# A change to a kernel

A Trainium2 kernel in raw Bass. Each change is traced through the code before it is run; then its result is given, and at the end why.

## The inputs

From the reference program:

~~~python
kernel_name = 'mk_adaln_attn_ffn_d2_seqx_r8_f1a274'
~~~

The reference program's inputs, by name, type and shape:

~~~text
x: float32 [4, 256, 256]
fside_BxSxS_0: float32 [4, 256, 256]
cond_512: float32 [4, 64]
L0_cond_w: float32 [256]
L0_cond_u: float32 [256]
L0_attn_Wq: float32 [256, 256]
L0_attn_Wk: float32 [256, 256]
L0_attn_Wv: float32 [256, 256]
L0_attn_Wo: float32 [256, 256]
L0_cond2_w: float32 [256]
L0_cond2_u: float32 [256]
L0_ffn_w1: float32 [1024, 256]
L0_ffn_g1: float32 [256]
L0_ffn_w2: float32 [1024, 256]
L0_ffn_g2: float32 [256]
L0_ffn_w3: float32 [256, 1024]
L0_ffn_g3: float32 [1024]
L1_cond_w: float32 [256]
L1_cond_u: float32 [256]
L1_attn_in_proj_w: float32 [1344, 256]
L1_attn_conv_w: float32 [768, 4]
L1_attn_conv_b: float32 [768]
L1_attn_dt_bias: float32 [64]
L1_attn_A_log: float32 [64]
L1_attn_D: float32 [64]
L1_attn_norm_w: float32 [512]
L1_attn_out_proj_w: float32 [256, 512]
L1_cond2_w: float32 [256]
L1_cond2_u: float32 [256]
L1_ffn_w_gate: float32 [8, 256]
L1_ffn_w1: float32 [8, 704, 256]
L1_ffn_w2: float32 [8, 256, 704]
L1_ffn_w3: float32 [8, 704, 256]
~~~

## The kernel

This version passes the check below. Parts that the changes do not touch are left out, as marked.

~~~python
import concourse.bass as bass
from concourse import mybir
from contextlib import ExitStack
from math import exp
P = 128
B, T, D = 4, 256, 256
N = B * T
CT = D // P
NT = N // P
HALF = 512
NCH = N // HALF
NH, HD = 16, 16
VW = 2 * HD
G4 = NH // 4
H = 1024
HT = H // P
# ... lines 17 to 31 left out
MAGIC = 1.5 * 2.0 ** 23
def build(nc, a, arow, ypair, out):
    F = mybir.dt.float32
    BF = mybir.dt.bfloat16
# ... lines 36 to 39 left out
    X = mybir.AxisListType.X
    with ExitStack() as ctx:
        def sb(name, shape, dt=F):
            return ctx.enter_context(nc.sbuf_tensor(name, shape, dt))
        def sem(name):
            return ctx.enter_context(nc.semaphore(name))
        ARENA = 30 * 1024
        arena_at = (nc.sbuf_base + 31) // 32 * 32
        arena = sb("arena", [P, ARENA])
        K = 1024
# ... lines 50 to 53 left out
        A = sb("A", [P, CT, N])
        R = sb("R", [P, 4, NCH, CT * HALF])
        ident = sb("ident", [P, P])
        identb = sb("identb", [P, P], BF)
        ones = sb("ones", [P, P])
# ... lines 59 to 86 left out
        wabs = sb("wabs", [P, 3])
        wsc = sb("wsc", [P, 3])
# ... lines 89 to 98 stand in the diff
        sums = [arena[:, w:w + K] for w in range(8 * K, 13 * K, K)]
        tiny = sb("tiny", [P, 2])
        dmats = [sb(f"dmat{i}", [P, N]) for i in range(2)]
        wter = arena[:, 27 * K:30 * K].bitcast(BF).rearrange("p (w n) -> p w n", w=3)
        def by_half(o):
            return arena[:, o * K:(o + 2) * K].rearrange("p (c a n) -> p c a n", c=NCH, a=CT)
        qT, kT = [by_half(13), R[:, 0].rearrange("p c (a n) -> p c a n", a=CT)], by_half(15)
# ... lines 106 to 136 stand in the diff
        def wide(o):
            return arena[:, o:o + 2 * K].rearrange("p (h t) -> p h t", h=SH)
# ... lines 139 to 146 left out
        def pair(o, n):
# ... lines 148 to 163 left out
        rows = arena[:, o:o + NT * D].rearrange("p (i n) -> p i n", i=NT)
# ... lines 165 to 173 left out
        sl = [arena[:, o + 768 * i:o + 768 * (i + 1)] for i in range(2)]
# ... lines 175 to 214 left out
        PS = ctx.enter_context(nc.psum_tensor("PS", [P, 8, HALF], F))
        PSB = PS[:, :, :].rearrange("p b n -> p (b n)")
        def bank(i, n=HALF):
            return PS[:, i, 0:n]
        ld = {k: sem("ld_" + k) for k in ("x", "f", "const", "small", "ffn", "attn", "ssd", "gb", "route")}
# ... lines 220 to 223 left out
        st_row = sem("st_row")
        st_y = sem("st_y")
# ... lines 226 to 238 stand in the diff
            def done(ins, name=own):
                count[name] = count.get(name, 0) + 1
                ins.then_inc(S[name], 1)
                eng.wait_ge(S[name], count[name])
# ... lines 243 to 245 left out
        def _(sp):
            def load(dst, src, group):
                sp.dma_start(dst, src).then_inc(ld[group], 16)
# ... lines 249 to 262 left out
            for n, m in (("inproj", inproj), ("outproj", outproj), ("convw", convw), ("convb", convb), ("dtb", dtb),
                         ("alog", alog), ("dskip", dskip), ("normw", normw), ("wgate", wgate), ("gtf", gtf), ("lef", lef),
                         ("cmask", cmask)):
                load(m[:], a[n], "ssd")
            for n, m in (("biota", biota), ("iop", iop), ("pcol", pcol), ("padrow", padrow), ("tcol", tcol)):
                load(m[:], a[n], "route")
# ... lines 269 to 276 stand in the diff
            sp.wait_ge(S["dve_tab"], 1)
            for b in range(BLK):
                r = b % RING
                if b >= RING:
                    sp.wait_ge(S["pe_y"], b - RING + 1)
                if b == 1:
                    sp.wait_ge(ld_xin[0], 16)
                e = sp.value_load(tab[0:1, b:b + 1], min_val=0, max_val=NE - 1)
                we = a["moe"][bass.ds(e, 1), :, :].rearrange("e p n -> (e p) n")
                sp.dma_start(ring[:, r, 0:CT * UPW], we[:, 0:CT * UPW]).then_inc(ld_ring[r], 16)
                sp.dma_start(ring[:, r, CT * UPW:EW], we[:, CT * UPW:EW]).then_inc(ld_dn[r], 16)
            sp.wait_ge(st_y, 16 * BLK)
# ... lines 289 to 293 left out
            for i in range(0, NT, 2):
                sp.wait_ge(S["dve_out"], i + 2)
                sp.dma_start(out[P * i:P * (i + 2), :].rearrange("(i p) n -> p i n", p=P), xtok[:, i:i + 2, :])\
                    .then_inc(st_out, 16)
            sp.wait_ge(st_out, 16 * NT // 2)
        @block.gpsimd
# ... lines 300 to 319 stand in the diff
                pool.tensor_tensor(stp[i % 2], dA[:, i, :].unsqueeze(2).broadcast_to([P, SH, Q]),
                                   step[:].unsqueeze(1).broadcast_to([P, SH, Q]), ALU.mult).then_inc(S["pool_stp"], 1)
            def masked_decay(i, half):
                pool.wait_ge(S["act_seg"], 4 * i + 2 * half + 2)
                pool.wait_ge(S["dve_tok"], i + 1)
                part = lm[i % 2][:, 32 * half:32 * half + 32, :]
                pool.tensor_tensor(part, part, gm[i % 2].unsqueeze(1).broadcast_to([P, 32, Q]), ALU.mult).then_inc(S["pool_m"], 1)
            pool.wait_ge(S["dve_dt"], 1)
            steps(0)
            pool.wait_ge(S["pe_gate"], NT)
# ... lines 330 to 353 left out
        def _(act):
# ... lines 355 to 364 left out
            def decay(i):
# ... lines 366 to 369 left out
                for n in range(4):
                    ct, b = divmod(n, 2)
                    sc.activation(dmats[i % 2][:, n * T:(n + 1) * T], notfirst[:], ACT.Copy,
                                  scale=dec[:, m, ct, 2 * c + b:2 * c + b + 1]).then_inc(S["act_decay"], 1)
# ... lines 374 to 377 left out
            def bonus(i):
                m, c = divmod(i, 2)
                if i:
                    act.wait_ge(S["dve_num"], i)
                for ct in range(CT):
                    cols = slice(ct * HALF, (ct + 1) * HALF)
                    sc.activation(sums[0][:, cols], fT[:, c, cols], ACT.Exp, bias=wu[:, m, 1, ct:ct + 1])\
                        .then_inc(S["act_euk"], 1)
            def reciprocal_guess(i):
                db, df = sums[4], sums[3]
                act.wait_ge(S["dve_den"], i + 1)
                done(sc.activation(db, df, ACT.Relu, bias=tiny[:, 0:1]))
                done(sc.activation(db, db, ACT.Ln, bias=tiny[:, 1:2]))
# ... lines 391 to 397 stand in the diff
                                   accum_out=wabs[:, w:w + 1]), "act_wabs")
            def sigmoid_x(m, c):
                act.wait_ge(ld["x"], 16)
                if m:
                    act.wait_ge(S["dve_x"], [0, 4, X_ATT + 4, X_FFN + 4][m] + 4 * c)
                sc.activation(A[:, :, c * HALF:(c + 1) * HALF], xT[:, :, c * HALF:(c + 1) * HALF], ACT.Sigmoid)\
                    .then_inc(S["act_sg"], 1)
# ... lines 405 to 407 left out
            for w in range(3):
                wv = R[:, 1 + w].rearrange("p c n -> p (c n)")
                sc.activation(wv, wv, ACT.Tanh, scale=winv[:, w:w + 1]).then_inc(S["act_tanh"], 1)
# ... lines 411 to 416 stand in the diff
                    act.wait_ge(S["pe_q"], CT * c + mt + 1)
                    for e in range(2):
                        sc.activation(qT[e][:, c, mt, :], bank(mt), ACT.Copy, scale=hmask[:, e:e + 1]).then_inc(S["act_q"], 1)
            def pt_copy(u):
                tt = (u // 4) % 2
                act.wait_ge(S["pe_pt"], u + 1)
                if u >= 2:
                    act.wait_ge(S["pe_z"], u - 1)
                n = 512 * (tt + 1)
                sc.activation(pt[u // 16][u % 2][:, 0:n], PSB[:, 4 * HALF:4 * HALF + n], ACT.Copy).then_inc(S["act_pt"], 1)
            def turned_sums(p):
                act.wait_ge(S["pe_r"], p + 1)
                sc.activation(rT[:, p % 2, :], PS[:, 6 + p % 2, 256:512], ACT.Copy).then_inc(S["act_rT"], 1)
            def weigh(u):
# ... lines 431 to 435 left out
                for j in range(4):
                    sc.activation(pr[u % 2][:, j, 0:n], PS[:, 2 * (u % 2) + j // 2, (j % 2) * 256:(j % 2) * 256 + n],
                                  ACT.Exp, bias=nmx[:, u % 2, j:j + 1],
                                  accum_out=esum[:, u // 2 % 2, 4 * (u % 2) + j:4 * (u % 2) + j + 1]).then_inc(S["act_exp"], 1)
# ... lines 440 to 447 left out
            for c in range(2):
                queries(c)
                for w in range(16):
# ... lines 451 to 454 left out
                    if w % 2 and w >= 3:
# ... lines 456 to 524 stand in the diff
            sc.preload_act_table_set(LN_EXP)
            done(sc.activation(anegb[:], alog[:], ACT.Exp), "act_exw")
            for k in range(XT):
                sc.activation(outproj[:, k, :], outproj[:, k, :], ACT.Copy, scale=normw[:, k:k + 1]).then_inc(S["act_opw"], 1)
# ... lines 529 to 532 left out
            sc.activation(soft, soft, ACT.Ln, bias=1.0).then_inc(S["act_sp2"], 1)
            def conv_start(n):
                act.wait_ge(S["pe_xbc"], n + 1)
                k, b = XBC_ORDER[n], XBC_BANK[n]
                done(sc.activation(xc[:, k, :], PSB[:, b * HALF:(b + 2) * HALF], ACT.Identity,
                                   scale=convw[:, k, 3:4], bias=convb[:, k:k + 1]), "act_cv")
            def decay_exp(n):
                act.wait_ge(S["pe_w"], n + 1)
                b = 1 - n % 2
                if n < NC:
                    m = Q * (n + 1)
                    dst, src = ddt[0:m, n].rearrange("p i h -> p (i h)"), PS[0:m, b, :]
                elif n == NC:
                    dst, src = es.rearrange("p c i h -> p (c i h)"), bank(b)
                else:
                    dst, src = est.rearrange("p c i h -> p (c i h)"), bank(b, 256)
# ... lines 549 to 578 left out
            def by_chunk(i):
# ... lines 580 to 582 left out
                for c in range(NC):
                    last = sc.activation(xbd[i % 2][:, :, c, :], xdt[i % 2].rearrange("p (h q) -> p h q", h=SH), ACT.Copy,
                                         scale=cmask[:, c:c + 1])
                last.then_inc(S["act_xbd"], 1)
            def turned(i):
                act.wait_ge(S["pe_t"], i + 1)
                if i >= 2:
                    act.wait_ge(S["pe_op"], i - 1)
                src = bank(2).rearrange("p (c l t) -> p l c t", c=NC, l=XT)
                sc.activation(hgT[i % 2].rearrange("p (l c t) -> p l c t", l=XT, c=NC), src, ACT.Copy)
                sc.activation(sqT[i % 2].rearrange("p (l c t) -> p l c t", l=XT, c=NC), src, ACT.Square).then_inc(S["act_hgt"], 1)
# ... lines 594 to 602 left out
            for i in range(NT):
# ... lines 604 to 619 left out
                if i == NT - 2:
                    sigmoid_x(3, 0)
                    sc.preload_act_table_set(LN_EXP)
            turned(NT - 1)
# ... lines 624 to 630 stand in the diff
                act.wait_ge(S["pe_xtok"], c + 1)
                sc.activation(xtok[:, 4 * c:4 * c + 4, :], PSB[:, (4 + 2 * c) * HALF:(6 + 2 * c) * HALF].rearrange("p (i n) -> p i n", i=4),
                              ACT.Copy).then_inc(S["act_xtok"], 1)
# ... lines 634 to 640 left out
            sc.activation(wt[:, 1, :], delta[:], ACT.Sigmoid, scale=-1.0).then_inc(S["act_xtok"], 1)
# ... lines 642 to 668 left out
        def _(dve):
# ... lines 670 to 706 left out
                    done(v.tensor_tensor(df, df, db, ALU.add), "dve_den")
# ... lines 708 to 710 left out
                    done(v.tensor_tensor(nf, nf, g, ALU.add), "dve_num")
# ... lines 712 to 720 left out
                done(v.tensor_tensor(a_, a_, R[:, m, c, :].rearrange("p (a n) -> p a n", a=CT), ALU.mult), "dve_A")
            def ternary_scales():
                dve.wait_ge(S["pe_wsum"], 1)
                done(v.tensor_scalar(wsc[:], bank(6, 3), 1.0 / (D * H), None, ALU.mult))
                done(v.tensor_scalar(winv[:], wsc[:], 1e-8, None, ALU.add))
                done(v.reciprocal(winv[:], winv[:]), "dve_winv")
                done(v.tensor_scalar(wtmp[:], wsc[:], -1.0, 1.0, ALU.mult, ALU.add))
                done(v.reciprocal(wtmp[:], wtmp[:]))
                done(v.tensor_scalar(wsc[:], wsc[:], 1.0, None, ALU.add))
                done(v.tensor_tensor(wtmp[:], wtmp[:], wsc[:], ALU.mult), "dve_ln")
# ... lines 731 to 733 left out
                    done(v.tensor_copy(kT[:, c, mt, :], bank(2 + mt)), "dve_k")
            def values(c):
                for i in range(4 * c, 4 * c + 4):
                    dve.wait_ge(S["pe_v"], i + 1)
                    done(v.tensor_copy(vv[:, i, :, 0:HD], bank(4 + i % 4, D).rearrange("p (h d) -> p h d", h=NH)), "dve_v")
            inputs(0)
            gate_step(0, 1)
# ... lines 741 to 750 stand in the diff
                dve.wait_ge(S["act_tanh"], w + 1)
                done(v.tensor_scalar(wter[:, w, :], R[:, 1 + w].rearrange("p c n -> p (c n)"), MAGIC, MAGIC,
                                     ALU.add, ALU.subtract), "dve_tern")
            dve.wait_ge(ld["const"], 6 * 16)
# ... lines 755 to 760 left out
            def add_attention(i):
                dve.wait_ge(S["pe_wo"], i + 1)
                sl = xT[:, :, i * P:(i + 1) * P]
                done(v.tensor_tensor(sl, sl, PS[:, 7, 0:256].rearrange("p (a n) -> p a n", a=CT), ALU.add), "dve_x")
# ... lines 765 to 770 left out
                done(v.tensor_tensor(zT[p // 2 % 2][:, o:o + 256], PS[:, 6 + p % 2, 0:256], rT[:, p % 2, :], ALU.mult), "dve_zn")
# ... lines 772 to 777 left out
                done(v.tensor_reduce(nmx[:, u % 2, :], src[:, :, 0:P * (tt + 1)], X, ALU.max, negate=True), "dve_max")
# ... lines 779 to 815 left out
            def add_x(psum, mt, ch, name):
                sl = xT[:, mt, ch * HALF:(ch + 1) * HALF]
# ... lines 818 to 891 stand in the diff
            dve.wait_ge(S["act_exw"], 2)
# ... lines 893 to 954 left out
            def add_out(i):
# ... lines 956 to 959 left out
                sl = xT[:, :, i * P:(i + 1) * P]
                done(v.tensor_tensor(sl, sl, t2, ALU.add), "dve_x")
# ... lines 962 to 1065 left out
        def _(pe):
            mm = nc.tensor.matmul
            def acc(dst, pairs, name=None):
                for n, (l, r) in enumerate(pairs):
                    last = mm(dst, l, r, start=(n == 0), stop=(n == len(pairs) - 1))
                if name:
                    last.then_inc(S[name], 1)
                return last
# ... lines 1074 to 1094 left out
            def scores(u):
# ... lines 1096 to 1100 left out
                ct, ch, t = g // 2, i // 4, (i % 4) * P
# ... lines 1102 to 1149 left out
            for c in range(2):
                projections(c)
                pe.wait_ge(S["act_q"], 4 * (c + 1))
                pe.wait_ge(S["dve_k"], 2 * (c + 1))
                pe.wait_ge(S["dve_v"], 4 * (c + 1))
                for w in range(18):
# ... lines 1156 to 1160 left out
                    if w >= 2:
                        values(u - 2)
# ... lines 1163 to 1233 stand in the diff
                last = acc(PS[:, 0, i * SH:(i + 1) * SH], [(A[:, kt, i * P:(i + 1) * P], inproj[:, kt, PROJ - SH:PROJ])
                                                           for kt in range(CT)])
            last.then_inc(S["pe_dt"], 1)
            def conv_in(n):
# ... lines 1238 to 1241 left out
                last.then_inc(S["pe_xbc"], 1)
# ... lines 1243 to 1423 left out
            ranks(0)
            logits(1)
# ... lines 1426 to 1434 stand in the diff
                pe.wait_ge(ld_xin[b % RING], 16 * (b // RING + 1))
                if b:
# ... lines 1437 to 1483 left out
X_ATT = NT
X_FFN = X_ATT + NT
X_SSD = X_FFN + NT
def arrange(x):
# ... lines 1488 to 1491 left out
    def pv(v):
        return np.ascontiguousarray(v.reshape(-1, P).T)
    def rows(v):
        return np.ascontiguousarray(np.broadcast_to(v, (P,) + v.shape))
# ... lines 1496 to 1502 left out
    wo = np.zeros((4, 4, VW, D), f4)
    wo[:, :, 0:HD] = x["L0_attn_Wo"].T.reshape(4, 4, HD, D)
    o["wo"] = wo.reshape(4, P, D).transpose(1, 0, 2)
# ... lines 1506 to 1512 stand in the diff
    o["convw"] = kt(x["L1_attn_conv_w"])
    o["convb"] = pv(x["L1_attn_conv_b"])
    o["dtb"] = rows(x["L1_attn_dt_bias"])
# ... lines 1516 to 1523 left out
    both = np.concatenate([w1[..., :full], w3[..., :full], w1[..., full:], w3[..., full:]], 3)
# ... lines 1525 to 1565 left out
~~~

## The check

Each version is built for the chip and then run in the instruction-level simulator with its race detector on. The run must end, and the outputs must be finite and agree with the reference within bounds. A version can fail by a data race, a semaphore race, a deadlock, NaN or inf, wrong values, a read of memory that it has not written, or a refusal by the build. The simulator fills memory that was never written with NaN and refuses most reads of bytes that still belong to an earlier tile.

## Change 1, to the kernel above

~~~diff
--- before.py
+++ after.py
@@ -89,10 +89,12 @@
         winv = sb("winv", [P, 3])
         wat = sb("wat", [P, 3])
         wtmp = sb("wtmp", [P, 3])
-        ss, root, msq, rms1 = (sb(n, [P, NT]) for n in ("ss", "root", "msq", "rms1"))
-        peak, oscale, iscale, ipeak = (sb(n, [P, 2, NT]) for n in ("peak", "oscale", "iscale", "ipeak"))
-        ss3, root3, msq3, rms3, peak3, oscale3, iscale3 = \
-            (sb(n, [P, NT]) for n in ("ss3", "root3", "msq3", "rms3", "peak3", "oscale3", "iscale3"))
+        msq, root, rms1 = (sb(n, [P, NT]) for n in ("msq", "root", "rms1"))
+        peak, den, iden, oscale = (sb(n, [P, NT, 2]) for n in ("peak", "den", "iden", "oscale"))
+        gcol, g127 = (sb(n, [P, CT, 2]) for n in ("gcol", "g127"))
+        magic, half, mhalf = (sb(n, [P, 1]) for n in ("magic", "half", "mhalf"))
+        ss3, msq3, root3, rms3, peak3, den3, oscale3, iscale3 = \
+            (sb(n, [P, NT]) for n in ("ss3", "msq3", "root3", "rms3", "peak3", "den3", "oscale3", "iscale3"))
         def halves(o):
             return arena[:, o * K:(o + 2) * K].rearrange("p (a n) -> p a n", a=CT)
         fT, fc, ek, ekv = halves(0), halves(2), halves(4), halves(6)
@@ -106,31 +108,30 @@
         zT = [arena[:, 17 * K + 512 * i:17 * K + 512 * (i + 1)] for i in range(2)]
         vv = arena[:, 18 * K:22 * K].rearrange("p (i h d) -> p i h d", i=NT, h=NH)
         pr = [arena[:, (22 + i) * K:(23 + i) * K].rearrange("p (j s) -> p j s", j=4) for i in range(2)]
-        pt = [[arena[:, 14 * K:15 * K], arena[:, 16 * K:17 * K]], [A[:, i, :] for i in range(2)]]
+        pt = [[arena[:, o * K:(o + 1) * K] for o in w] for w in ((14, 16), (13, 15))]
         wqkv = arena[:, 24 * K:25 * K + 512].rearrange("p (w k n) -> p w k n", w=3, k=CT)
         wo = arena[:, 25 * K + 512:26 * K + 512].rearrange("p (g n) -> p g n", g=4)
         nmx = sb("nmx", [P, 2, 4])
         esum = sb("esum", [P, 2, 8])
         rinv = sb("rinv", [P, 2, 8])
         rT = sb("rT", [P, 2, 256])
-        gb = arena[:, 0:2 * D + H]
-        FO = 2 * D + H
+        gb = arena[:, 0:H]
+        diagg = arena[:, K:K + 2 * CT * P].rearrange("p (a l n) -> p a l n", a=CT, l=2)
+        FO = K + 2 * CT * P
         def ffn(k, words=K):
             return arena[:, FO + k:FO + k + words]
-        atok = [ffn(c * K).rearrange("p (i n) -> p i n", i=4) for c in range(2)]
-        zz = [[ffn((2 + 2 * c + l) * K).rearrange("p (i n) -> p i n", i=4) for l in range(2)] for c in range(2)]
-        zs = [[ffn((o + l) * K).rearrange("p (i n) -> p i n", i=4) for l in range(2)] for o in (6, 12)]
-        xqb = [[ffn(8 * K + 512 * (2 * c + l), 512).bitcast(BF).rearrange("p (i n) -> p i n", i=4) for l in range(2)]
-               for c in range(2)]
-        xqT = [ffn((10 + l) * K).bitcast(BF).rearrange("p (a n) -> p a n", a=CT) for l in range(2)]
-        z3 = ffn(12 * K, 8 * K).rearrange("p (i n) -> p i n", i=NT)
-        hh = [ffn((20 + i) * K) for i in range(2)]
-        sw = [ffn(22 * K + 512 * i, 512) for i in range(2)]
-        sq3 = ffn(23 * K)
-        y3 = [ffn((2 + i) * K) for i in range(2)]
-        hqT = [ffn(4 * K + 512 * i, 512).bitcast(BF).rearrange("p (k n) -> p k n", k=HT) for i in range(2)]
-        hq = [ffn(24 * K + 512 * i, 512).bitcast(BF) for i in range(2)]
-        otok = [ffn(25 * K + 256 * i, 256) for i in range(2)]
+        def two(o, n):
+            return [ffn(o + n * i, n) for i in range(2)]
+        sqf = [ffn(c * K).rearrange("p (a n) -> p a n", a=CT) for c in range(2)]
+        yq = [ffn((2 + l) * K).rearrange("p (a n) -> p a n", a=CT) for l in range(2)]
+        xqT = [ffn((4 + l) * K).bitcast(BF).rearrange("p (a n) -> p a n", a=CT) for l in range(2)]
+        hh, sw = two(6 * K, K), two(8 * K, 512)
+        sq3 = ffn(9 * K)
+        z3 = [ffn((10 + i) * K) for i in range(4)]
+        y3 = two(14 * K, K)
+        hq = [w.bitcast(BF) for w in two(16 * K, 512)]
+        hqT = [w.bitcast(BF).rearrange("p (k n) -> p k n", k=HT) for w in two(17 * K, 512)]
+        otok = two(18 * K, 256)
         sg = R[:, 0:2].rearrange("p m c n -> p (m c n)").rearrange("p (i n) -> p i n", i=NT)
         xc = arena[:, 6 * K + 512:12 * K + 512].rearrange("p (a n) -> p a n", a=6)
         spent = inproj[:].rearrange("p a n -> p (a n)")
@@ -226,13 +227,13 @@
         st_out = sem("st_out")
         NAMES = """dve_self act_self pool_self pe_cond act_cond dve_fmin act_euk dve_fc dve_den act_guess dve_R dve_scan
             act_wabs act_ek pe_wsum dve_winv act_tanh dve_tern act_exw act_atanh dve_ln act_sg dve_A pe_q pe_k pe_v
-            act_q dve_k dve_v pe_sc dve_max act_exp pe_pt act_pt pe_z dve_zn pe_wo dve_x pe_at act_atok pool_z2
-            act_ss dve_var act_sqrt dve_scale pool_zs dve_xq pe_xqt act_xqt pe_h act_sw dve_h act_ss3 pool_z3
-            dve_var3 act_sqrt3 dve_scale3 act_y3 dve_hq pe_hqt act_hqt pe_o act_o pe_ot pe_gate act_gate pe_xbc
+            act_q dve_k dve_v pe_sc dve_max act_exp pe_pt act_pt pe_z dve_zn pe_wo dve_x pe_at act_atok dve_xq pe_h
+            act_sw dve_h act_ss3 pool_z3 dve_scale3 act_y3 dve_hq pe_hqt pe_o act_o pe_ot pe_gate act_gate pe_xbc
             act_cv dve_cv act_xc pe_dt dve_dtx act_sp2 dve_dt pe_tok dve_tok pool_stp pe_seg act_seg pool_m pe_yd
             pe_yo dve_hg act_opw pe_op pe_lg dve_mask pe_rank dve_tab pe_xtok act_xtok pe_xbt act_xbt act_si dve_hb
             pe_y act_y dve_tokv pe_ids dve_gid dve_out pe_up pe_w act_w dve_xdt dve_xw pe_s act_s act_xbd pe_t
-            act_hgt act_rs dve_dec act_decay pool_pad dve_rinv pe_r act_rT dve_num""".split()
+            act_hgt act_rs dve_dec act_decay pool_pad dve_rinv pe_r act_rT dve_num act_sq dve_hqt dve_iden dve_msq
+            dve_peak pe_rows pe_ss pool_diag pool_osc pool_osc3 pool_root pool_root3""".split()
         S = {n: sem(n) for n in NAMES}
         def chained(eng, own):
             count = {}
@@ -269,8 +270,9 @@
             sp.wait_ge(S["dve_R"], 8)
             sp.wait_ge(S["act_euk"], 16)
             load(gb, a["gb"], "gb")
+            load(gcol[:], a["gcol"], "gb")
             for c in range(2):
-                sp.wait_ge(S["act_atok"], c + 3)
+                sp.wait_ge(S["act_atok"], c + 1)
                 sp.dma_start(arow[512 * c:512 * (c + 1), :].rearrange("(i p) n -> p i n", p=P), rows[:, 4 * c:4 * c + 4, :])\
                     .then_inc(st_row, 16)
             sp.wait_ge(S["pe_op"], NT)
@@ -300,20 +302,53 @@
         def _(pool):
             done = chained(pool, "pool_self")
             pool.memset(vv[:, :, :, HD:VW], 0.0).then_inc(S["pool_pad"], 1)
-            pool.wait_ge(ld["gb"], 16)
-            def per_token(w, c, n):
-                return w[:, c * 4:(c + 1) * 4].unsqueeze(2).broadcast_to([P, 4, n])
-            for c in range(2):
-                pool.wait_ge(S["act_atok"], c + 1)
-                pool.tensor_tensor(zz[c][1], atok[c], gb[:, D:2 * D].unsqueeze(1).broadcast_to([P, 4, D]), ALU.mult)\
-                    .then_inc(S["pool_z2"], 1)
-            pool.wait_ge(S["dve_scale"], 1)
-            pool.wait_ge(S["pool_z2"], 2)
-            for c in range(2):
-                pool.tensor_tensor(zs[c][1], zz[c][1], per_token(iscale[:, 1, :], c, D), ALU.mult).then_inc(S["pool_zs"], 1)
+            done(pool.memset(half[:], 0.5))
+            done(pool.memset(mhalf[:], -0.5))
+            pool.wait_ge(ld["gb"], 32)
+            pool.wait_ge(ld["const"], 6 * 16)
+            for ct in range(CT):
+                for l in range(2):
+                    last = pool.tensor_scalar(diagg[:, ct, l, :], ident[:], gcol[:, ct, l:l + 1], None, ALU.mult)
+            last.then_inc(S["pool_diag"], 1)
+            def roots(c):
+                t = slice(4 * c, 4 * c + 4)
+                pool.wait_ge(S["dve_msq"], c + 1)
+                pool.tensor_tensor(root[:, t], msq[:, t], half[:].broadcast_to([P, 4]), ALU.pow).then_inc(S["pool_root"], 1)
+                done(pool.tensor_tensor(rms1[:, t], msq[:, t], mhalf[:].broadcast_to([P, 4]), ALU.pow))
+            def out_scales(c):
+                t, four = slice(4 * c, 4 * c + 4), [P, 4, 2]
+                pool.wait_ge(S["dve_den"], 8 + c + 1)
+                done(pool.tensor_tensor(oscale[:, t, :], den[:, t, :], rms1[:, t].unsqueeze(2).broadcast_to(four), ALU.mult))
+                pool.tensor_tensor(oscale[:, t, :], oscale[:, t, :], wat[:, 0:2].unsqueeze(1).broadcast_to(four), ALU.mult)\
+                    .then_inc(S["pool_osc"], 1)
+            def weighted(i):
+                pool.wait_ge(S["dve_h"], 2 * i + 2)
+                if i >= 4:
+                    pool.wait_ge(S["act_y3"], i - 3)
+                pool.tensor_tensor(z3[i % 4], hh[i % 2], gb, ALU.mult).then_inc(S["pool_z3"], 1)
+            def roots3(p):
+                t = slice(2 * p, 2 * p + 2)
+                pool.wait_ge(S["act_ss3"], 2 * p + 2)
+                done(pool.tensor_scalar(msq3[:, t], ss3[:, t], 1.0 / H, 1e-8, ALU.mult, ALU.add))
+                pool.tensor_tensor(root3[:, t], msq3[:, t], half[:].broadcast_to([P, 2]), ALU.pow).then_inc(S["pool_root3"], 1)
+                done(pool.tensor_tensor(rms3[:, t], msq3[:, t], mhalf[:].broadcast_to([P, 2]), ALU.pow))
+                done(pool.tensor_scalar(rms3[:, t], rms3[:, t], wat[:, 2:3], None, ALU.mult))
+            def out_scales3(p):
+                t = slice(2 * p, 2 * p + 2)
+                pool.wait_ge(S["dve_scale3"], p + 1)
+                pool.tensor_tensor(oscale3[:, t], den3[:, t], rms3[:, t], ALU.mult).then_inc(S["pool_osc3"], 1)
+            roots(0)
+            roots(1)
+            out_scales(0)
+            out_scales(1)
             for i in range(NT):
-                pool.wait_ge(S["dve_h"], 2 * i + 2)
-                pool.tensor_tensor(z3[:, i, :], hh[i % 2], gb[:, 2 * D:2 * D + H], ALU.mult).then_inc(S["pool_z3"], 1)
+                weighted(i)
+                if i >= 2 and i % 2 == 0:
+                    roots3(i // 2 - 1)
+                if i >= 3 and i % 2:
+                    out_scales3(i // 2 - 1)
+            roots3(NT // 2 - 1)
+            out_scales3(NT // 2 - 1)
             def steps(i):
                 if i >= 2:
                     pool.wait_ge(S["pe_seg"], 4 * (i - 1))
@@ -391,7 +426,6 @@
                 sc.activation(db, db, ACT.Exp, scale=-1.0).then_inc(S["act_guess"], 1)
             bonus(0)
             reciprocal_guess(0)
-            bonus(1)
             act.wait_ge(ld["ffn"], 48)
             for w in range(3):
                 done(sc.activation(A[:].rearrange("p a n -> p (a n)"), R[:, 1 + w].rearrange("p c n -> p (c n)"), ACT.Abs,
@@ -411,6 +445,7 @@
             sc.preload_act_table_set(LN_EXP)
             act.wait_ge(S["dve_ln"], 1)
             sc.activation(wat[:], wtmp[:], ACT.Ln).then_inc(S["act_atanh"], 1)
+            bonus(1)
             act.wait_ge(ld["attn"], 48)
             def queries(c):
                 for mt in range(CT):
@@ -456,69 +491,55 @@
                         turned_sums(u // 2 - 1)
                     if u + 4 * c < 7 * FRAME:
                         gate_part(u + 4 * c)
+                if c:
+                    sc.preload_act_table(ACT.Sigmoid)
                 pt_copy(16 * c + 15)
+                if c:
+                    sigmoid_x(1, 0)
                 turned_sums(8 * c + 7)
                 if c == 0:
                     for n in range(16, 20):
                         gate_part(n)
-            act.wait_ge(S["pe_z"], 32)
-            def turned(c):
-                for l in range(2):
-                    act.wait_ge(S["pe_xqt"], 2 * c + l + 1)
-                    sc.activation(xqT[l][:, :, c * HALF:(c + 1) * HALF],
-                                  PS[:, 6 - 2 * c + l, :].bitcast(BF).rearrange("p (a n) -> p a n", a=CT), ACT.Copy)\
-                        .then_inc(S["act_xqt"], 1)
-            def hidden(k):
-                act.wait_ge(S["pe_h"], k + 1)
-                if k >= 2:
-                    act.wait_ge(S["dve_h"], k - 1)
-                sc.activation(sw[k % 2], bank(2 * (k % 2)), ACT.Silu, scale=oscale[:, 0, k // 2:k // 2 + 1])\
-                    .then_inc(S["act_sw"], 1)
-            sigmoid_x(1, 0)
             sigmoid_x(1, 1)
+            sc.preload_act_table(ACT.Silu)
             for c in range(2):
-                act.wait_ge(S["pe_at"], c + 1)
-                n = (6 - 2 * c) * HALF
-                done(sc.activation(atok[c].rearrange("p i n -> p (i n)"), PSB[:, n:n + 2 * HALF], ACT.Copy), "act_atok")
-                for i in range(4):
-                    done(sc.activation(hh[0][:, 0:D], atok[c][:, i, :], ACT.Square, accum_out=ss[:, 4 * c + i:4 * c + i + 1]),
-                         "act_ss")
-            act.wait_ge(S["dve_var"], 1)
-            sc.activation(root[:], msq[:], ACT.Sqrt).then_inc(S["act_sqrt"], 1)
-            turned(0)
-            turned(1)
-            for s in range(2 * NT):
+                act.wait_ge(S["dve_A"], 3 + c)
+                sc.activation(sqf[c], A[:, :, c * HALF:(c + 1) * HALF], ACT.Square).then_inc(S["act_sq"], 1)
+            def silu(i):
+                act.wait_ge(S["pool_osc"], i // 4 + 1)
+                for k in (2 * i, 2 * i + 1):
+                    act.wait_ge(S["pe_h"], k + 1)
+                    if k >= 2:
+                        act.wait_ge(S["dve_h"], k - 1)
+                    sc.activation(sw[k % 2], bank(2 * (k % 2)), ACT.Silu, scale=oscale[:, i, 0:1]).then_inc(S["act_sw"], 1)
+            def squares(i):
+                act.wait_ge(S["dve_h"], 2 * i + 2)
+                done(sc.activation(sq3, hh[i % 2], ACT.Square, accum_out=ss3[:, i:i + 1]), "act_ss3")
+            def scaled(i):
+                act.wait_ge(S["dve_scale3"], i // 2 + 1)
+                if i >= 2:
+                    act.wait_ge(S["dve_hq"], i - 1)
+                sc.activation(y3[i % 2], z3[i % 4], ACT.Identity, scale=iscale3[:, i:i + 1], bias=magic[:])\
+                    .then_inc(S["act_y3"], 1)
+            def out_rows(i):
+                act.wait_ge(S["pe_o"], i + 1)
+                act.wait_ge(S["pool_osc3"], i // 2 + 1)
+                if i >= 2:
+                    act.wait_ge(S["pe_ot"], i - 1)
+                sc.activation(otok[i % 2], PS[:, 4, 256 * (i % 2):256 * (i % 2) + D], ACT.Copy, scale=oscale3[:, i:i + 1])\
+                    .then_inc(S["act_o"], 1)
+            for s in range(NT + 6):
                 if s < NT:
-                    hidden(2 * s)
-                    hidden(2 * s + 1)
-                if 1 <= s <= NT:
-                    i = s - 1
-                    act.wait_ge(S["dve_h"], 2 * i + 2)
-                    done(sc.activation(sq3, hh[i % 2], ACT.Square, accum_out=ss3[:, i:i + 1]), "act_ss3")
-                if s in (4, 8):
-                    c = s // 4 - 1
-                    act.wait_ge(S["dve_var3"], c + 1)
-                    sc.activation(root3[:, 4 * c:4 * c + 4], msq3[:, 4 * c:4 * c + 4], ACT.Sqrt).then_inc(S["act_sqrt3"], 1)
-                if 0 <= s - 7 < NT:
-                    i = s - 7
-                    act.wait_ge(S["pe_o"], i + 1)
-                    if i >= 2:
-                        act.wait_ge(S["pe_ot"], i - 1)
-                    sc.activation(otok[i % 2], bank(4, D), ACT.Copy, scale=oscale3[:, i:i + 1]).then_inc(S["act_o"], 1)
-                if 0 <= s - 6 < NT:
-                    i = s - 6
-                    act.wait_ge(S["pe_hqt"], i + 1)
-                    if i >= 2:
-                        act.wait_ge(S["pe_o"], i - 1)
-                    sc.activation(hqT[i % 2], PS[:, 6 + i % 2, :].bitcast(BF).rearrange("p (k n) -> p k n", k=HT),
-                                  ACT.Copy).then_inc(S["act_hqt"], 1)
-                if 0 <= s - 4 < NT:
-                    i = s - 4
-                    act.wait_ge(S["dve_scale3"], i // 4 + 1)
-                    if i >= 2:
-                        act.wait_ge(S["dve_hq"], i - 1)
-                    sc.activation(y3[i % 2], z3[:, i, :], ACT.Copy, scale=iscale3[:, i:i + 1]).then_inc(S["act_y3"], 1)
-                if s == 12:
+                    silu(s)
+                if 0 <= s - 6:
+                    out_rows(s - 6)
+                if 0 <= s - 1 < NT:
+                    squares(s - 1)
+                if s == NT:
+                    sc.preload_act_table(ACT.Sigmoid)
+                if 0 <= s - 3 < NT:
+                    scaled(s - 3)
+                if s == 11:
                     sigmoid_x(2, 0)
             sigmoid_x(2, 1)
             act.wait_ge(ld["ssd"], 12 * 16)
@@ -624,7 +645,7 @@
             inverse_root(NT - 1)
             sc.preload_act_table(ACT.Sigmoid)
             def token_rows(c):
-                act.wait_ge(S["pe_at"], c + 3)
+                act.wait_ge(S["pe_at"], c + 5)
                 sc.activation(rows[:, 4 * c:4 * c + 4, :], PSB[:, (4 + 2 * c) * HALF:(6 + 2 * c) * HALF].rearrange("p (i n) -> p i n", i=4),
                               ACT.Copy).then_inc(S["act_atok"], 1)
             def token_x(c):
@@ -741,10 +762,10 @@
             gate_step(0, 0)
             gate_step(0, 2)
             gate_step(0, 3)
-            ternary_scales()
             gate_step(0, 5)
             gate_step(0, 6)
             gate(0, 0)
+            ternary_scales()
             inputs(1)
             gate_step(1, 1)
             def ternary(w):
@@ -818,74 +839,90 @@
                 done(v.tensor_tensor(sl, sl, psum, ALU.add), name)
             dve.wait_ge(S["act_atanh"], 1)
             done(v.tensor_scalar(wat[:], wat[:], 0.5 / 127.0, None, ALU.mult))
+            dve.wait_ge(ld["gb"], 32)
+            done(v.tensor_scalar(g127[:], gcol[:], 127.0, None, ALU.mult))
+            done(v.memset(magic[:], MAGIC))
             gate(1, 0)
             gate(1, 1)
-            dve.wait_ge(ld["gb"], 16)
-            def round_clip(dst, w, name):
-                done(v.tensor_scalar(w, w, 127.0, -128.0, ALU.min, ALU.max))
-                done(v.tensor_scalar(dst, w, MAGIC, MAGIC, ALU.add, ALU.subtract), name)
-            for c in range(2):
-                dve.wait_ge(S["act_atok"], c + 1)
-                done(v.tensor_tensor(zz[c][0], atok[c], gb[:, 0:D].unsqueeze(1).broadcast_to([P, 4, D]), ALU.mult))
-                done(v.tensor_reduce(peak[:, 0, 4 * c:4 * c + 4], zz[c][0], X, ALU.max, apply_absolute_value=True))
-            dve.wait_ge(S["act_ss"], NT)
-            done(v.tensor_scalar(msq[:], ss[:], 1.0 / D, 1e-8, ALU.mult, ALU.add), "dve_var")
-            for c in range(2):
-                dve.wait_ge(S["pool_z2"], c + 1)
-                done(v.tensor_reduce(peak[:, 1, 4 * c:4 * c + 4], zz[c][1], X, ALU.max, apply_absolute_value=True))
-            pair = [P, 2, NT]
-            dve.wait_ge(S["act_sqrt"], 1)
-            done(v.reciprocal(rms1[:], root[:]))
-            r1 = rms1[:].unsqueeze(1).broadcast_to(pair)
-            done(v.tensor_tensor(peak[:], peak[:], r1, ALU.mult))
-            done(v.tensor_scalar(peak[:], peak[:], 1e-4, None, ALU.max))
-            done(v.reciprocal(ipeak[:], peak[:]))
-            done(v.scalar_tensor_tensor(iscale[:], ipeak[:], 127.0, r1, ALU.mult, ALU.mult), "dve_scale")
-            done(v.tensor_tensor(oscale[:], peak[:], wat[:, 0:2].unsqueeze(2).broadcast_to(pair), ALU.mult))
-            for c in range(2):
-                done(v.tensor_tensor(zs[c][0], zz[c][0], iscale[:, 0, 4 * c:4 * c + 4].unsqueeze(2).broadcast_to([P, 4, D]),
-                                     ALU.mult))
+            def peaks(p):
+                dve.wait_ge(S["pe_at"], p + 1)
+                b = 2 * (p % 2)
+                done(v.tensor_reduce(peak[:, 2 * p:2 * p + 2, :], PS[:, b:b + 2, :].rearrange("p i (l n) -> p i l n", l=2), X,
+                                     ALU.max, apply_absolute_value=True), "dve_peak")
+            def mean_squares(c):
+                dve.wait_ge(S["pe_ss"], c + 1)
+                done(v.tensor_scalar(msq[:, 4 * c:4 * c + 4], PS[:, 4, 4 * c:4 * c + 4], 1.0 / D, 1e-8, ALU.mult, ALU.add), "dve_msq")
+            def denominators(c):
+                t = slice(4 * c, 4 * c + 4)
+                dve.wait_ge(S["pool_root"], c + 1)
+                done(v.scalar_tensor_tensor(den[:, t, :], root[:, t].unsqueeze(2).broadcast_to([P, 4, 2]), 1e-4, peak[:, t, :],
+                                            ALU.mult, ALU.max), "dve_den")
+                done(v.reciprocal(iden[:, t, :], den[:, t, :]), "dve_iden")
+            def quantised(c):
+                cols = slice(c * HALF, (c + 1) * HALF)
+                dve.wait_ge(S["pe_rows"], c + 1)
                 for l in range(2):
-                    if l == 1:
-                        dve.wait_ge(S["pool_zs"], c + 1)
-                    round_clip(xqb[c][l], zs[c][l], "dve_xq")
+                    for ct in range(CT):
+                        done(v.scalar_tensor_tensor(yq[l][:, ct, :], A[:, ct, cols], g127[:, ct, l:l + 1],
+                                                    bank((5 + l, 7 - 3 * l)[c]), ALU.mult, ALU.mult))
+                    done(v.tensor_scalar(xqT[l][:, :, cols], yq[l], MAGIC, MAGIC, ALU.add, ALU.subtract), "dve_xq")
+            peaks(0)
+            peaks(1)
+            mean_squares(0)
+            peaks(2)
+            denominators(0)
+            peaks(3)
+            mean_squares(1)
+            quantised(0)
+            denominators(1)
+            quantised(1)
             def add_tok(i):
                 dve.wait_ge(S["pe_ot"], i + 1)
                 sl = xT[:, :, i * P:(i + 1) * P]
-                done(v.tensor_tensor(sl, sl, PS[:, 5, 0:256].rearrange("p (a n) -> p a n", a=2), ALU.add), "dve_x")
-            for s in range(2 * NT):
+                o = 256 * (i % 2)
+                done(v.tensor_tensor(sl, sl, PS[:, 7, o:o + 256].rearrange("p (a n) -> p a n", a=2), ALU.add), "dve_x")
+            def products(i):
+                if i >= 2:
+                    dve.wait_ge(S["pool_z3"], i - 1)
+                    dve.wait_ge(S["act_ss3"], i - 1)
+                for k in (2 * i, 2 * i + 1):
+                    dve.wait_ge(S["act_sw"], k + 1)
+                    done(v.scalar_tensor_tensor(hh[i % 2][:, (k % 2) * HALF:(k % 2 + 1) * HALF], bank(2 * (k % 2) + 1),
+                                                oscale[:, i, 1:2], sw[k % 2], ALU.mult, ALU.mult), "dve_h")
+            def peaks3(i):
+                dve.wait_ge(S["pool_z3"], i + 1)
+                done(v.tensor_reduce(peak3[:, i:i + 1], z3[i % 4], X, ALU.max, apply_absolute_value=True))
+            def scales3(p):
+                t = slice(2 * p, 2 * p + 2)
+                dve.wait_ge(S["pool_root3"], p + 1)
+                done(v.scalar_tensor_tensor(den3[:, t], root3[:, t], 1e-4, peak3[:, t], ALU.mult, ALU.max))
+                done(v.reciprocal(iscale3[:, t], den3[:, t]))
+                done(v.tensor_scalar(iscale3[:, t], iscale3[:, t], 127.0, None, ALU.mult), "dve_scale3")
+            def whole(i):
+                dve.wait_ge(S["act_y3"], i + 1)
+                if i >= 2:
+                    dve.wait_ge(S["pe_hqt"], i - 1)
+                done(v.tensor_scalar(hq[i % 2], y3[i % 2], MAGIC, None, ALU.subtract), "dve_hq")
+            def turned_hidden(i):
+                dve.wait_ge(S["pe_hqt"], i + 1)
+                if i >= 2:
+                    dve.wait_ge(S["pe_o"], i - 1)
+                done(v.tensor_copy(hqT[i % 2], PS[:, 5 + i % 2, :].bitcast(BF).rearrange("p (k n) -> p k n", k=HT)), "dve_hqt")
+            dve.wait_ge(S["pool_osc"], 2)
+            for s in range(NT + 6):
                 if s < NT:
-                    if s >= 2:
-                        dve.wait_ge(S["pool_z3"], s - 1)
-                        dve.wait_ge(S["act_ss3"], s - 1)
-                    for k in (2 * s, 2 * s + 1):
-                        dve.wait_ge(S["act_sw"], k + 1)
-                        done(v.scalar_tensor_tensor(hh[s % 2][:, (k % 2) * HALF:(k % 2 + 1) * HALF], bank(2 * (k % 2) + 1),
-                                                    oscale[:, 1, s:s + 1], sw[k % 2], ALU.mult, ALU.mult), "dve_h")
-                if 1 <= s <= NT:
-                    dve.wait_ge(S["pool_z3"], s)
-                    done(v.tensor_reduce(peak3[:, s - 1:s], z3[:, s - 1, :], X, ALU.max, apply_absolute_value=True))
-                if s in (4, 8):
-                    c = s // 4 - 1
-                    t = slice(4 * c, 4 * c + 4)
-                    dve.wait_ge(S["act_ss3"], s)
-                    done(v.tensor_scalar(msq3[:, t], ss3[:, t], 1.0 / H, 1e-8, ALU.mult, ALU.add), "dve_var3")
-                    dve.wait_ge(S["act_sqrt3"], c + 1)
-                    done(v.reciprocal(rms3[:, t], root3[:, t]))
-                    done(v.tensor_tensor(peak3[:, t], peak3[:, t], rms3[:, t], ALU.mult))
-                    done(v.tensor_scalar(peak3[:, t], peak3[:, t], 1e-4, None, ALU.max))
-                    done(v.tensor_scalar(oscale3[:, t], peak3[:, t], wat[:, 2:3], None, ALU.mult))
-                    done(v.reciprocal(iscale3[:, t], peak3[:, t]))
-                    done(v.scalar_tensor_tensor(iscale3[:, t], iscale3[:, t], 127.0, rms3[:, t], ALU.mult, ALU.mult), "dve_scale3")
-                if 0 <= s - 8:
-                    add_tok(s - 8)
+                    products(s)
+                if 0 <= s - 4 < NT:
+                    whole(s - 4)
                 if 0 <= s - 5 < NT:
-                    i = s - 5
-                    dve.wait_ge(S["act_y3"], i + 1)
-                    if i >= 2:
-                        dve.wait_ge(S["pe_hqt"], i - 1)
-                    round_clip(hq[i % 2], y3[i % 2], "dve_hq")
-                if s == 13:
+                    turned_hidden(s - 5)
+                if 0 <= s - 6:
+                    add_tok(s - 6)
+                if 0 <= s - 1 < NT:
+                    peaks3(s - 1)
+                if s % 2 == 0 and 0 <= s // 2 - 1 < NT // 2:
+                    scales3(s // 2 - 1)
+                if s == 12:
                     gate(2, 0)
             gate(2, 1)
             dve.wait_ge(ld["ssd"], 12 * 16)
@@ -1163,71 +1200,80 @@
                     if w in (7, 11, 15):
                         project((u - 7) // 4)
                 project(4 * c + 3)
-            def turn_in(c):
-                pe.wait_ge(S["dve_A"], 3 + c)
+            def turn_in(p):
+                pe.wait_ge(S["pool_diag"], 1)
+                pe.wait_ge(S["dve_A"], 3 + p // 2)
+                if p >= 2:
+                    pe.wait_ge(S["dve_peak"], p - 1)
+                for i in (2 * p, 2 * p + 1):
+                    o = bank(i % 4).rearrange("p (l a n) -> p a l n", l=2, a=CT)
+                    for ct in range(CT):
+                        last = mm(o[:, ct], A[:, ct, i * P:(i + 1) * P], diagg[:, ct], start=True, stop=True)
+                last.then_inc(S["pe_at"], 1)
+            def square_sums(c):
+                pe.wait_ge(S["act_sq"], c + 1)
                 for i in range(4):
-                    for ct in range(CT):
-                        n = (6 - 2 * c) * HALF + i * D + ct * P
-                        last = nc.tensor.transpose(PSB[:, n:n + P],
-                                                   A[:, ct, (4 * c + i) * P:(4 * c + i + 1) * P], ident[:])
-                last.then_inc(S["pe_at"], 1)
-            def turn_back(c):
-                pe.wait_ge(S["act_atok"], c + 1)
+                    last = acc(PS[:, 4, 4 * c + i:4 * c + i + 1], [(sqf[c][:, ct, i * P:(i + 1) * P], ones[:, 0:1]) for ct in range(CT)])
+                last.then_inc(S["pe_ss"], 1)
+            def scale_rows(c):
+                pe.wait_ge(S["dve_iden"], c + 1)
                 for l in range(2):
-                    pe.wait_ge(S["dve_xq"], 2 * c + l + 1)
-                    o = PS[:, 6 - 2 * c + l, :].bitcast(BF)
-                    for ct in range(CT):
-                        for i in range(4):
-                            last = nc.tensor.transpose(o[:, ct * HALF + i * P:ct * HALF + (i + 1) * P],
-                                                       xqb[c][l][:, i, ct * P:(ct + 1) * P], identb[:])
-                    last.then_inc(S["pe_xqt"], 1)
-            def hidden(k):
-                i, half = divmod(k, 2)
-                if k >= 2:
-                    pe.wait_ge(S["dve_h"], k - 1)
-                for l in range(2):
-                    last = acc(bank(2 * (k % 2) + l),
-                               [(xqT[l][:, ct, i * P:(i + 1) * P], wter[:, l, ct * H + half * HALF:ct * H + (half + 1) * HALF])
-                                for ct in range(CT)])
-                last.then_inc(S["pe_h"], 1)
+                    for i in range(4):
+                        last = mm(PS[:, (5 + l, 7 - 3 * l)[c], i * P:(i + 1) * P],
+                                  iden[:, 4 * c + i, l:l + 1].broadcast_to([P, P]), ident[:], start=True, stop=True)
+                last.then_inc(S["pe_rows"], 1)
+            def hidden(i):
+                pe.wait_ge(S["dve_xq"], 2 * (i // 4) + 2)
+                for k in (2 * i, 2 * i + 1):
+                    if k >= 2:
+                        pe.wait_ge(S["dve_h"], k - 1)
+                    for l in range(2):
+                        last = acc(bank(2 * (k % 2) + l),
+                                   [(xqT[l][:, ct, i * P:(i + 1) * P], wter[:, l, ct * H + (k % 2) * HALF:ct * H + (k % 2 + 1) * HALF])
+                                    for ct in range(CT)])
+                    last.then_inc(S["pe_h"], 1)
+            def turn_hidden(i):
+                pe.wait_ge(S["dve_hq"], i + 1)
+                if i >= 2:
+                    pe.wait_ge(S["dve_hqt"], i - 1)
+                o = PS[:, 5 + i % 2, :].bitcast(BF)
+                for k in range(HT):
+                    last = nc.tensor.transpose(o[:, k * P:(k + 1) * P], hq[i % 2][:, k * P:(k + 1) * P], identb[:])
+                last.then_inc(S["pe_hqt"], 1)
+            def down(i):
+                pe.wait_ge(S["dve_hqt"], i + 1)
+                if i >= 2:
+                    pe.wait_ge(S["act_o"], i - 1)
+                acc(PS[:, 4, 256 * (i % 2):256 * (i % 2) + D], [(hqT[i % 2][:, k, :], wter[:, 2, k * D:(k + 1) * D]) for k in range(HT)],
+                    "pe_o")
+            def turn_out(i):
+                pe.wait_ge(S["act_o"], i + 1)
+                if i >= 2:
+                    pe.wait_ge(S["dve_x"], X_ATT + i - 1)
+                for ct in range(CT):
+                    n = 256 * (i % 2) + ct * P
+                    last = nc.tensor.transpose(PS[:, 7, n:n + P], otok[i % 2][:, ct * P:(ct + 1) * P], ident[:])
+                last.then_inc(S["pe_ot"], 1)
             turn_in(0)
             turn_in(1)
-            turn_back(0)
-            turn_back(1)
+            square_sums(0)
+            turn_in(2)
+            turn_in(3)
+            square_sums(1)
+            scale_rows(0)
+            pe.wait_ge(S["dve_peak"], 4)
             pe.wait_ge(S["dve_tern"], 3)
-            pe.wait_ge(S["act_xqt"], 2)
-            pe.wait_ge(S["dve_x"], X_ATT)
             hidden(0)
-            hidden(1)
-            for s in range(2 * NT):
-                if 0 <= s - 7 < NT:
-                    i = s - 7
-                    pe.wait_ge(S["act_o"], i + 1)
-                    if i:
-                        pe.wait_ge(S["dve_x"], X_ATT + i)
-                    for ct in range(CT):
-                        last = nc.tensor.transpose(PS[:, 5, ct * P:(ct + 1) * P], otok[i % 2][:, ct * P:(ct + 1) * P], ident[:])
-                    last.then_inc(S["pe_ot"], 1)
-                if 0 <= s - 6 < NT:
-                    i = s - 6
-                    pe.wait_ge(S["act_hqt"], i + 1)
-                    if i:
-                        pe.wait_ge(S["act_o"], i)
-                    acc(bank(4, D), [(hqT[i % 2][:, k, :], wter[:, 2, k * D:(k + 1) * D]) for k in range(HT)], "pe_o")
-                if s + 1 < NT:
-                    if s + 1 == 4:
-                        pe.wait_ge(S["act_xqt"], 4)
-                    hidden(2 * s + 2)
-                    hidden(2 * s + 3)
+            scale_rows(1)
+            for s in range(NT + 6):
+                if 1 <= s + 1 < NT:
+                    hidden(s + 1)
+                if 0 <= s - 6:
+                    turn_out(s - 6)
+                if 0 <= s - 4 < NT:
+                    turn_hidden(s - 4)
                 if 0 <= s - 5 < NT:
-                    i = s - 5
-                    pe.wait_ge(S["dve_hq"], i + 1)
-                    if i >= 2:
-                        pe.wait_ge(S["act_hqt"], i - 1)
-                    o = PS[:, 6 + i % 2, :].bitcast(BF)
-                    for k in range(HT):
-                        last = nc.tensor.transpose(o[:, k * P:(k + 1) * P], hq[i % 2][:, k * P:(k + 1) * P], identb[:])
-                    last.then_inc(S["pe_hqt"], 1)
+                    down(s - 5)
             pe.wait_ge(ld["ssd"], 12 * 16)
             pe.wait_ge(S["dve_A"], 6)
             for i in range(NT):
@@ -1426,9 +1472,9 @@
             pe.wait_ge(S["dve_x"], X_SSD)
             token_rows(1)
             ranks(1)
-            pe.wait_ge(S["act_atok"], 3)
+            pe.wait_ge(S["act_atok"], 1)
             token_x(0)
-            pe.wait_ge(S["act_atok"], 4)
+            pe.wait_ge(S["act_atok"], 2)
             token_x(1)
             block_tokens()
             def turn_block(b):
@@ -1506,7 +1552,8 @@
     o["w1T"] = kt(x["L0_ffn_w1"].T).reshape(P, -1)
     o["w2T"] = kt(x["L0_ffn_w2"].T).reshape(P, -1)
     o["w3T"] = kt(x["L0_ffn_w3"].T).reshape(P, -1)
-    o["gb"] = rows(np.concatenate([x["L0_ffn_g1"], x["L0_ffn_g2"], x["L0_ffn_g3"]]))
+    o["gb"] = rows(x["L0_ffn_g3"])
+    o["gcol"] = np.stack([pv(x["L0_ffn_g1"]), pv(x["L0_ffn_g2"])], 2)
     w = x["L1_attn_in_proj_w"]
     o["inproj"] = kt(w.T)
     o["outproj"] = kt(x["L1_attn_out_proj_w"].T)
~~~

### Trace

1. Hunks in order.
   - Tables: new `msq/root/rms1`, `peak/den/iden/oscale` as [P,NT,2], `gcol`, `g127`, `magic`, `half`, `mhalf`.
   - Arena: `pt[1]` leaves `A` for 13K/15K, `gb` shrinks to H, `diagg` takes 1K..1.5K, and the FFN buffers are relaid from FO=1536.
   - Semaphores: names are dropped and added.
   - SP: a `gcol` load is added, and the `act_atok` wait becomes c+1.
   - Pool: `diagg`, roots by `ALU.pow`, output scales and a 4-slot `z3`.
   - ACT: `bonus(1)` moves, sigmoids move earlier, and the FFN loop is new.
   - DVE: `ternary_scales` moves later; peaks, denominators, quantising and the FFN loop are new.
   - PE: `turn_in` by diagonal, `square_sums`, `scale_rows`, FFN stages on banks 0-7.
   - Host: `gb` and the new `gcol`.

2. `pt[1]`. `by_half(13)` puts q half 0 at 13K and half 1 at 14K; `by_half(15)` puts k half 0 at 15K and half 1 at 16K. For u>=16 the copy goes to 13K/15K, whose half-0 data was for the first pass. Can the copy overtake a score read? `pt_copy(16)` waits `pe_pt` 17, after the first pass's scores on PE. Closed. `A` no longer holds pt, which frees `sigmoid_x(1,0)` to run before `turned_sums(15)`. It waits `dve_x` 4, which the first four `add_attention` calls supply.

3. Counts. `act_atok` now rises only in `token_rows`: 1, 2, matching the SP and PE waits. `pe_at` reaches 4 through `turn_in`, so `c + 5` is right. `dve_den` reaches 8 in the gate, as `act_euk` 16 = 8 bonuses x 2 suggests, so 9 and 10 are `denominators(0)` and `(1)`. The `gb` group totals 32, and Pool and DVE both wait for 32.

4. First access. The `gb` and `diagg` words overlay `fT`; SP loads after `dve_R` 8 and `act_euk` 16, and Pool writes `diagg` after that load. `magic` is set by DVE before `gate(1,0)`, and ACT uses it after `dve_scale3`. `half`/`mhalf` are completed on Pool through `done`. The FFN area ends at FO+18K+512=20480, below `wter` at 27K. `z3` (11776..15872) overlays pt words, but Pool writes only after `dve_h`, behind `pe_h`, which PE issues after its last attention matmul.

5. `ternary_scales` now follows `gate(0,0)`. Could the gate need something ACT does after `dve_winv`? `gate(0,0)` reads sigmoid output; where `sigmoid_x(0,·)` is called is left out (405-407). No printed line shows a cycle. `bonus(1)` needs `dve_num` 1, supplied earlier in DVE order.

6. Arithmetic. `turn_in` gives A transposed times g, in columns l*256+ct*128, and `peaks` reduces n=256 into [P,2,2]. `den=max(1e-4*root,peak)` makes 127/den equal to the old scale, and `oscale=den*rms*wat` matches. `scale_rows` multiplies a broadcast `iden` column by identity, which gives iden[n] on every row. Without a clip the magnitude stays about 127. Values hold.

7. Deadlock in the FFN loop. PE at s does `hidden(s+1)`, `turn_out(s-6)`, `turn_hidden(s-4)`, `down(s-5)`.
   - s=4: `turn_hidden(0)` needs `whole(0)`, which needs `scaled(0)` at ACT s=3, then `scales3(0)` at DVE s=2, then `roots3(0)` after Pool's `weighted(2)`, which needs `dve_h` 6 from `products(2)`, issued before `scales3(0)`.
   - s=6: `out_rows(0)` needs `pe_o` 1 from PE s=5 and `pool_osc3` 1 from Pool i=3.
   - s=13: `turn_out(7)` needs `out_rows(7)`, then `down(7)` at s=12.
   - `gate(2,0)` at s=12 needs `dve_x` 12, reached by `add_tok(3)` at s=9.

   No cycle.

8. Slots. `z3[i%4]` waits `act_y3` i-3, so `scaled(i-4)` is done, and `peaks3(i-4)` precedes `products(i)`. `hh` waits `pool_z3` and `act_ss3` i-1. `hqT` waits `pe_o` i-1, `otok` waits `pe_ot` i-1, and `hq` waits `pe_hqt` i-1. All byte reuse is ordered.

9. Bank 4 early. `square_sums(0)` writes columns 0..3 and `square_sums(1)` writes columns 4..7 of bank 4. DVE's `mean_squares(0)` reads columns 0..3. Is `square_sums(1)` ordered after that read? Its own wait is `act_sq` 2, from `dve_A` 4, earlier than any peak. Before it, `turn_in(3)` waits `dve_peak` 2, meaning `peaks(1)`; DVE issues `mean_squares(0)` after `peaks(1)`, and `dve_peak` 3 is not awaited until later. No line awaits `dve_msq` on PE. TensorE write and VectorE read of one bank, same quadrants, are unordered. The Trainium skill's PSUM page says any such pair collides when simultaneous, disjoint columns included, and the rule is to guard by bank, not address.

10. Bank 4 in the loop. Removed: `if i: pe.wait_ge(S["act_o"], i)`. Added: `if i >= 2: pe.wait_ge(S["act_o"], i - 1)` with halves `256 * (i % 2)`. Trip i=1 has no `act_o` wait of its own. PE s=6 runs `turn_out(0)`, which waits `act_o` 1, before `down(1)`; that orders `out_rows(0)` first. In general `down(i)` at s=i+5 follows `turn_out(i-1)`, which waits `act_o` i. So the suspicion closes for bank 4 here: `out_rows(i-1)` has finished before `down(i)` starts.

11. Bank 7. `turn_out(i)` waits `dve_x` X_ATT+i-1, so `add_tok(i-2)` is done; is `add_tok(i-1)`? PE at s-1 then ran `turn_hidden(i+1)` and `down(i)`, the latter behind `turned_hidden(i)`, issued on DVE at s-1 just before `add_tok(i-1)`. `hidden(s+1)` at s waits `dve_h` for `products(s)`, which DVE issues after `add_tok(i-1)`, but `hidden` runs only while s+1<8, that is s<=6. At s=7, i=1: `turn_out(1)` waits `act_o` 2; ACT's `out_rows(1)` follows `silu(7)`, which needs only `dve_h` 14, from `products(6)`, earlier than `add_tok(0)` at DVE s=6. So `turn_out(1)` writes columns 256..511 of bank 7 with no order against DVE reading columns 0..255. A second unordered pair.

12. Weighing. Values, byte ownership and progress hold. What stays open is steps 9 and 11: TensorE writing a bank that VectorE reads in the same quadrants, with no wait between. Step 9 is met first: after `peaks(1)` both engines are released close together, with PE having `turn_in(2)` and `turn_in(3)` in front. Bytes are disjoint, so a byte-only detector would let it through; a bank-wise one reports a conflict. The forecast is a PSUM bank conflict, with a pass nearly as likely.

Verdict before the run: it fails with a data race (chance of passing: 47 in 100).

### Result

The version failed with a data race.

~~~text
PsumBankConflict: PSUM bank conflict (core 0): DVE READ(PS) and the earlier PE WRITE(PS) both use PSUM bank 4, partitions 0-31, and nothing orders them: the earlier instruction is PE instruction #827 and engine DVE is only synchronized with PE instructions through #818.
Prior Instruction I-4739 :  PE Matmult wait:S[act_sq]>=2 out=[dt.float32@PS_set+2052:[[4096, 128], [1, 1]]] in=[dt.float32@ones_set:[[128, 128], [1, 1]], dt.float32@arena_set+2560:[[30720, 128], [1, 128]]] start_tensor_calc=True stop_tensor_calc=False tile_size=(128, 128) tile_position=(0, 0) 
Current Instruction I-2743 : DVE TensorScalarPtr wait:S[pe_ss]>=1 out=[dt.float32@msq_set:[[8, 128], [1, 4]]] in=[dt.float32@PS_set+2048:[[4096, 128], [1, 4]], 0.00390625, 0.00000001] op0=AluOpType.mult reverse0=False op1=AluOpType.add reverse1=False apply_transpose=False is_tensor_scalar_addr=False is_scalar_tensor_tensor=False is_tensor_tensor_scan=False negate_second_output=False  update:S[dve_msq]++1
~~~

## Trying a fix

Step 9 found it: PE #827 is `square_sums(1)` writing bank 4, the DVE read is `mean_squares(0)`, synchronized only through #818. PE needs `dve_msq` 1 first. Step 11's bank 7 pair has the same slip, so `turn_out(i)` should await `add_tok(i - 1)`.

~~~diff
--- before.py
+++ after.py
@@ -1213,4 +1213,6 @@
             def square_sums(c):
                 pe.wait_ge(S["act_sq"], c + 1)
+                if c:
+                    pe.wait_ge(S["dve_msq"], c)
                 for i in range(4):
                     last = acc(PS[:, 4, 4 * c + i:4 * c + i + 1], [(sqf[c][:, ct, i * P:(i + 1) * P], ones[:, 0:1]) for ct in range(CT)])
@@ -1249,6 +1251,6 @@
             def turn_out(i):
                 pe.wait_ge(S["act_o"], i + 1)
-                if i >= 2:
-                    pe.wait_ge(S["dve_x"], X_ATT + i - 1)
+                if i:
+                    pe.wait_ge(S["dve_x"], X_ATT + i)
                 for ct in range(CT):
                     n = 256 * (i % 2) + ct * P
~~~

`dve_msq` 1 comes after `pe_ss` 1, `peaks(0)` and `peaks(1)`, all supplied before `square_sums(1)`, so the new wait closes bank 4 without a cycle. `dve_x` X_ATT + i comes from `add_tok(i - 1)` at DVE trip i + 5, while `turn_out(i)` runs at PE trip i + 6, and `gate(2, 0)` follows `add_tok(6)`. The remaining risk is a later fault that stopping here hid, in left-out lines or the new `ALU.pow` arithmetic; a pass is likely. Chance of passing: 84 in 100.

The patched version passed the check.

The run confirms that both waits keep the check clean and end without a deadlock; nothing was run on a chip. By the code they cure the conflicts on banks 4 and 7. They give up overlap: `square_sums(1)` stays behind `mean_squares(0)`, and `turn_out(i)` behind `add_tok(i - 1)`, although the column halves of bank 7 stay. The `square_sums` hunk was not run alone, so no run proves that the `turn_out` hunk was needed.

## Why change 1 failed

The rule is the one on the Trainium skill's PSUM page: order by bank and quadrant, not by address. It decides both pairs. Before the change, mean squares came from ACT's `accum_out=ss`, with no PE sums in PSUM, and the transposes of `otok` into bank 5 stood behind `if i: pe.wait_ge(S["dve_x"], X_ATT + i)`. By that page, simultaneous accesses of this kind raise a hardware error and mostly give the reader wrong data, even at disjoint columns.

The trace in hindsight. Step 9 decided it, with the right pair, bank and missing `dve_msq` wait.

Step 11's finding stands in the code: nothing else puts `turn_out(1)` behind `add_tok(0)`. No run showed that conflict, because the failing run stopped at bank 4 and the patched version orders both pairs.

Step 5 rested on left-out lines about the sigmoid calls. The patched version keeps the moved `ternary_scales` and `bonus(1)` and passes, which settles that doubt, along with the `pow` roots and the progress of the FFN loop, for the simulator.

To carry over. When a change puts two results in different columns of one PSUM bank, check that any two accesses of that bank by different engines in the same 32-partition quadrant, reads or writes, are ordered one after the other, whatever the columns.
